# A change to a kernel

A Trainium2 kernel in raw Bass. Each change is traced through the code before it is run; then its result is given, and at the end why.

## The inputs

From the reference program:

~~~python
kernel_name = 'mk_gnn_preln_d1_gnn_r8_7db78e'
~~~

The reference program's inputs, by name, type and shape:

~~~text
x: float32 [6250, 64]
src: int32 [200000]
dst: int32 [200000]
edge_attr_64: float32 [200000, 64]
L0_gnn_Wq: float32 [3, 64, 64]
L0_gnn_bq: float32 [3, 64]
L0_gnn_Wk: float32 [3, 64, 64]
L0_gnn_bk: float32 [3, 64]
L0_gnn_Wv: float32 [3, 64, 64]
L0_gnn_bv: float32 [3, 64]
L0_gnn_We: float32 [3, 64, 64]
L0_gnn_Ws: float32 [3, 64, 64]
L0_gnn_bs: float32 [3, 64]
L0_gnn_ln_gamma: float32 [2, 64]
L0_gnn_ln_beta: float32 [2, 64]
~~~

## The kernel

This version passes the check below. Parts that the changes do not touch are left out, as marked.

~~~python
from contextlib import ExitStack
import numpy as np
import concourse.bass as bass
from concourse import mybir
F32 = mybir.dt.float32
I32 = mybir.dt.int32
ALU = mybir.AluOpType
ACT = mybir.ActivationFunctionType
AX = mybir.AxisListType.X
N, E, D, LAYERS = 6250, 200000, 64, 3
P = 128
EPS = 1e-5
BLOCKS = -(-N // P)
# ... lines 14 to 25 stand in the diff
NG = 7
GROUPS = BLOCKS // NG
# ... lines 28 to 35 stand in the diff
            return ctx.enter_context(nc.sbuf_tensor(name, shape, dt))
        def sem(name):
            return ctx.enter_context(nc.semaphore(name))
        iota_i = sb("iota_i", [P, STEPS], I32)
        iota_row = sb("iota_row", [P, STEPS])
# ... lines 41 to 103 stand in the diff
        work = sb("work", [P, BLOCKS, D])
        stat = sb("stat", [P, BLOCKS])
        spread = sb("spread", [P, BLOCKS])
        deviation = sb("deviation", [P, BLOCKS])
        inverse = sb("inverse", [P, BLOCKS])
# ... lines 109 to 116 stand in the diff
        wk_sb = sb("wk_sb", [D, ZW])
        wv_sb = sb("wv_sb", [2 * D, D])
        ws_sb = sb("ws_sb", [HW, D])
        wqk = sb("wqk", [D + 1, ZW])
        gamma_sb = sb("gamma_sb", [P, D])
        beta_sb = sb("beta_sb", [P, D])
        bank = [ctx.enter_context(nc.psum_tensor(f"bank{i}", [P, 512], F32)) for i in range(8)]
        dst_row, alpha_row = bank[0], bank[1]
# ... lines 125 to 168 stand in the diff
                sp.dma_start(wk_sb[:, :], w_keys[bass.ds(l, 1), :, :].rearrange("o a b -> (o a) b")).then_inc(weights_in, 16)
            def load_out_weights(l):
                sp.dma_start(wv_sb[:, :], w_values[bass.ds(l, 1), :, :].rearrange("o a b -> (o a) b")).then_inc(s_w, 16)
                sp.dma_start(ws_sb[:, :], w_skip[bass.ds(l, 1), :, :].rearrange("o a b -> (o a) b")).then_inc(s_w, 16)
            def load_norm(l):
                sp.dma_start(gamma_sb[:, :], gamma[bass.ds(l, 1), :].partition_broadcast(P)).then_inc(s_norm, 16)
                sp.dma_start(beta_sb[:, :], beta[bass.ds(l, 1), :].partition_broadcast(P)).then_inc(s_norm, 16)
            def store_h(l):
                sp.wait_ge(h_ready, l + 1)
                sp.dma_start(node_view(h_table), hx[:, :, 0:D]).then_inc(h_stored, 16)
                sp.wait_ge(qq_ready, (l + 1) * GROUPS)
# ... lines 180 to 215 stand in the diff
                load_out_weights(l)
                load_norm(l)
                sp.wait_ge(wqk_ready, l + 1)
                sp.sem_inc(passed_sp, 1)
                load_weights(l + 1)
                edge_phase(l)
# ... lines 222 to 224 left out
            sp.wait_ge(out_ready, 1)
            whole = N // P
            sp.dma_start(out[0:whole * P, :].rearrange("(b p) d -> p b d", p=P), work[:, 0:whole, :]).then_inc(s_out, 16)
            sp.dma_start(out[whole * P:N, :], work[0:N - whole * P, whole, :]).then_inc(s_out, 16)
            sp.wait_ge(s_out, 32)
        @block.gpsimd
# ... lines 231 to 253 stand in the diff
            return t.rearrange("p (o d) -> p o d", o=1).broadcast_to([P, BLOCKS, t.shape[1]])
        @block.vector
        def _(dve):
            V = nc.vector
            def chain(name, base=0):
                n = [0]
                def step(instruction):
                    n[0] += 1
# ... lines 262 to 337 stand in the diff
                did(V.tensor_scalar(spread[:, :], stat[:, :], 1.0 / D, None, ALU.mult))
                did(V.tensor_tensor(work[:, :, :], src, spread_over(spread[:, :], D), ALU.subtract))
                did(V.tensor_tensor(new[:, :, :], work[:, :, :], work[:, :, :], ALU.mult))
                did(V.tensor_reduce(stat[:, :], new[:, :, :], AX, ALU.add))
                V.tensor_scalar(spread[:, :], stat[:, :], 1.0 / D, EPS, ALU.mult, ALU.add).then_inc(variance_ready, 1)
                dve.wait_ge(deviation_ready, n + 1)
# ... lines 344 to 353 left out
                return finish
            def keep_qq(n):
                with dve.Fori(0, GROUPS) as g:
                    dve.wait_ge(qq_done, n * GROUPS + g + 1)
                    for k, i in enumerate(range(0, NG, 3)):
                        m = min(3, NG - i)
# ... lines 360 to 384 stand in the diff
                dve.wait_ge(barred_ready, g + 1)
                dve.wait_ge(alpha_row_ready, g + 1)
                dve.sem_inc(passed_dve, 1)
                V.tensor_tensor_reduce(masked[:, u % 2, :], alpha_row[:, 0:C], barred[:, u % 2, :], 1.0, LOW, ALU.add, ALU.max,
                                       max_step[:, u:u + 1]).then_inc(max_step_ready, 1)
                dve.wait_ge(less_before_ready, g + 1)
# ... lines 391 to 430 stand in the diff
                V.reciprocal(inverse[:, :], stat[:, :]).then_inc(weights_ready, 1)
                dve.wait_ge(weights_ready, l + 1)
                dve.sem_inc(passed_dve, 1)
                with dve.Fori(0, GROUPS) as g:
                    V.tensor_tensor(mean_g[:, :, :], u_all[:, bass.ds(g * NG, NG), 0:2 * D],
                                    spread_over(inverse[:, bass.ds(g * NG, NG)], 2 * D), ALU.mult).then_inc(mean_ready, 1)
# ... lines 437 to 452 left out
            did = chain(last_dve)
# ... lines 454 to 462 left out
        def _(act):
            A = nc.scalar
            def barred_of(g, u):
                act.wait_ge(at_node_ready, g + 1)
                A.activation(barred[:, u % 2, :], at_node[:, u % 2, :], ACT.Copy, bias=LOW, scale=-LOW)\
                    .then_inc(barred_ready, 1)
            def step(g, u, ahead=True):
                act.wait_ge(less_now_ready, g + 2)
                A.activation(prob_row[:, u % 2, :], masked[:, u % 2, :], ACT.Exp, bias=less_now[:, u:u + 1])\
                    .then_inc(prob_row_ready, 1)
# ... lines 473 to 490 stand in the diff
                A.activation(wqk[:, :], bank[7][0:D + 1, 0:ZW], ACT.Copy, scale=float(D) ** -0.5).then_inc(wqk_ready, 1)
                with act.Fori(0, GROUPS) as g:
                    A.activation(hx_g[:, :, 0:D + 1], hx[:, bass.ds(g * NG, NG), 0:D + 1], ACT.Copy).then_inc(hx_g_ready, 1)
                    act.wait_ge(qt_done, n * GROUPS + g + 1)
                    A.activation(ht[0:D + 1, 0:4, :], bank[0][0:D + 1, :].rearrange("p (i n) -> p i n", n=P), ACT.Copy)
                    A.activation(ht[0:D + 1, 4:NG, :], bank[1][0:D + 1, 0:(NG - 4) * P].rearrange("p (i n) -> p i n", n=P),
# ... lines 497 to 519 left out
            outputs(LAYERS - 1)
            act.wait_ge(shifted_ready, 1)
            A.activation(exps[:, :, :], work[:, :, :], ACT.Exp).then_inc(exp_ready, 1)
            act.wait_ge(sum_ready, 1)
            A.activation(deviation[:, :], spread[:, :], ACT.Ln).then_inc(log_ready, 1)
# ... lines 525 to 595 stand in the diff
                pe.wait_ge(wqk_ready, n + 1)
                pe.sem_inc(passed_pe, 1)
                with pe.Fori(0, GROUPS) as g:
                    pe.wait_ge(hx_g_ready, n * GROUPS + g + 1)
                    for i in range(NG):
                        last = T.transpose(bank[i // 4][0:D + 1, (i % 4) * P:(i % 4 + 1) * P],
# ... lines 602 to 604 left out
                    for i in range(NG):
                        last = product(bank[2 + i // 3][:, (i % 3) * ZW:(i % 3 + 1) * ZW], ht[0:D + 1, i, :], wqk[:, :])
                    last.then_inc(qq_done, 1)
                    pe.wait_ge(qq_ready, n * GROUPS + g + 1)
            def outputs(l):
                pe.wait_ge(s_w, (l + 1) * 32)
                pe.sem_inc(passed_pe, 1)
                with pe.Fori(0, GROUPS) as g:
                    pe.wait_ge(mean_ready, l * GROUPS + g + 1)
                    for i in range(NG):
                        last = T.transpose(bank[i // 4][:, (i % 4) * P:(i % 4 + 1) * P],
# ... lines 616 to 618 left out
                    for i in range(NG):
                        last = T.transpose(bank[2 + i // 4][0:HW, (i % 4) * P:(i % 4 + 1) * P],
# ... lines 621 to 624 left out
                    for i in range(NG):
                        product(bank[4][:, i * D:(i + 1) * D], zt[:, i, :], wv_sb[:, :], True, False)
                        last = product(bank[4][:, i * D:(i + 1) * D], ht[:, i, :], ws_sb[:, :], False, True)
# ... lines 628 to 636 left out
def kernel(x, src, dst, edge_attr_64, L0_gnn_Wq, L0_gnn_bq, L0_gnn_Wk, L0_gnn_bk, L0_gnn_Wv, L0_gnn_bv, L0_gnn_We,
# ... lines 638 to 641 left out
    src, dst, edge_attr = np.asarray(src), np.asarray(dst), np.asarray(edge_attr_64)
    wq, wk, wv, we, ws = map(np.asarray, (L0_gnn_Wq, L0_gnn_Wk, L0_gnn_Wv, L0_gnn_We, L0_gnn_Ws))
    bq, bk, bv, bs = (np.asarray(b)[:, None, :] for b in (L0_gnn_bq, L0_gnn_bk, L0_gnn_bv, L0_gnn_bs))
    def turned(a):
        return a.transpose(0, 2, 1)
    dst_padded = np.concatenate([dst, np.full(EPAD - E, FAR, dst.dtype)])
# ... lines 648 to 655 stand in the diff
        "w_values": np.concatenate([wv, we], axis=1),
        "w_skip": np.concatenate([ws, bs, bv], axis=1),
        "gamma": np.asarray(L0_gnn_ln_gamma),
        "beta": np.asarray(L0_gnn_ln_beta),
    }
# ... lines 661 to 665 left out
~~~

## The check

Each version is built for the chip and then run in the instruction-level simulator with its race detector on. The run must end, and the outputs must be finite and agree with the reference within bounds. A version can fail by a data race, a semaphore race, a deadlock, NaN or inf, wrong values, a read of memory that it has not written, or a refusal by the build. The simulator fills memory that was never written with NaN and refuses most reads of bytes that still belong to an earlier tile. The race detector takes semaphore waits and drains, with what follows from them, as order. Queue order serves between TensorE's matmuls and transposes, except in the row-tile case below; on another engine it does not order a compute instruction's write after an earlier compute instruction's read, whatever the distance. It also counts as data races, when nothing orders them, two engines on one PSUM bank and 32-partition quadrant, reads included; two matmuls from different row tiles of one tiling mode into one bank and quadrant; and two Pool instructions in which different Q7 cores both read or both write the same 16 partitions, the cores being counted from each operand's start partition. A wait on an engine's compute instruction covers its earlier compute instructions. Most reads of SBUF or PSUM bytes last written under another tensor's name are refused, padding included.

## Change 1, to the kernel above

~~~diff
--- before.py
+++ after.py
@@ -14,12 +14,17 @@
 NPAD = BLOCKS * P
 TILES = 4
 C = TILES * P
-LOG_C = C.bit_length() - 1
-SLOTS = 4
-STEPS = -(-(E // C + BLOCKS) // SLOTS) * SLOTS
-ROUNDS = STEPS // SLOTS
-SAMPLE = 32
-EPAD = P * BLOCKS * SAMPLE
+CHUNKS = 392
+SLOTS = 8
+ROUNDS = CHUNKS // SLOTS
+EPAD = CHUNKS * C
+ROWS = EPAD // P
+ROW_BLOCKS = -(-ROWS // P)
+CHUNK_BLOCKS = -(-CHUNKS // P)
+ROW_GROUPS = -(-ROW_BLOCKS // 4)
+STEPS = CHUNKS + BLOCKS - 1
+BODY = 4
+LATE = 4
 FAR = 1 << 20
 ZW = 2 * D + 1
 HW = D + 2
@@ -28,8 +33,8 @@
 LOW = -1e30
 NORM_OPS, MEAN_OPS = 7, 1
 LOWER = -1e35
-assert EPAD >= E + C and GROUPS * NG == BLOCKS
-def program(nc, x, ends, dst_rows, edge_attr, wq_t, w_keys, w_values, w_skip, gamma, beta, out):
+assert EPAD >= E and CHUNKS % SLOTS == 0 and STEPS % BODY == 0 and GROUPS * NG == BLOCKS
+def program(nc, x, src_rows, dst_rows, dst_last, edge_attr, wq_t, w_keys, w_values, w_skip, gamma, beta, out):
     h_table = nc.dram_tensor("h_table", (NPAD, D), F32).ap()
     with ExitStack() as ctx:
         def sb(name, shape, dt=F32):
@@ -41,63 +46,36 @@
         iota_pi = sb("iota_pi", [P, 1], I32)
         iota_p = sb("iota_p", [P, 1])
         ident = sb("ident", [P, P])
-        ones = sb("ones", [P, 1])
-        dst_all = sb("dst_all", [P, BLOCKS * SAMPLE], I32)
-        below = sb("below", [P, BLOCKS + 1, BLOCKS])
-        limits = sb("limits", [P, BLOCKS + 1])
-        limit_p = sb("limit_p", [P, 1])
-        coarse = sb("coarse", [P, BLOCKS + 1])
-        row_f = sb("row_f", [P, 1])
-        row_i = sb("row_i", [P, 1], I32)
-        window = sb("window", [P, SAMPLE], I32)
-        fine = sb("fine", [P, SAMPLE])
-        fine_n = sb("fine_n", [P, 1])
-        start_col = sb("start_col", [P, 1])
-        shift_a = sb("shift_a", [P, P])
-        shift_b = sb("shift_b", [P, P])
-        next_less = sb("next_less", [P, P])
-        less_prev = sb("less_prev", [P, P])
-        earlier = sb("earlier", [P, P])
-        n_edges = sb("n_edges", [P, 1])
-        end_col = sb("end_col", [P, 1])
-        end_step = sb("end_step", [P, 1])
-        n_i = sb("n_i", [P, 1], I32)
-        n_shifted = sb("n_shifted", [P, 1], I32)
-        n_steps = sb("n_steps", [P, 1])
-        first_step = sb("first_step", [P, 1])
-        base = sb("base", [P, 1])
-        base_step = sb("base_step", [P, 1])
-        begun = sb("begun", [P, STEPS])
-        left_f = sb("left_f", [1, STEPS])
-        left_i = sb("left_i", [1, STEPS], I32)
-        left_t = sb("left_t", [1, STEPS], I32)
-        left_n = sb("left_n", [1, STEPS])
-        step_tiles = sb("step_tiles", [1, STEPS], I32)
-        is_later = sb("is_later", [P, P])
-        at_f = sb("at_f", [1, STEPS])
-        at_c = sb("at_c", [1, STEPS])
-        step_edge = sb("step_edge", [1, STEPS], I32)
-        step_block = sb("step_block", [1, STEPS], I32)
+        rows_f = sb("rows_f", [P, 2, ROW_BLOCKS, P])
+        dst_f = sb("dst_f", [P, ROW_BLOCKS * P])
+        src_i = sb("src_i", [P, ROW_BLOCKS * P], I32)
+        last_i = sb("last_i", [P, CHUNK_BLOCKS], I32)
+        last_b = sb("last_b", [P, CHUNK_BLOCKS], I32)
+        last_f = sb("last_f", [P, CHUNK_BLOCKS])
+        chunk_i = sb("chunk_i", [P, CHUNK_BLOCKS], I32)
+        chunk_f = sb("chunk_f", [P, CHUNK_BLOCKS])
+        steps_to = sb("steps_to", [P, CHUNK_BLOCKS])
+        ones_pp = sb("ones_pp", [P, P])
+        at_chunk = sb("at_chunk", [P, STEPS])
+        step_chunk = sb("step_chunk", [1, STEPS], I32)
+        chunk_steps = sb("chunk_steps", [1, CHUNK_BLOCKS * P], I32)
         node_0 = sb("node_0", [P, STEPS])
         same = sb("same", [P, STEPS])
         cap = sb("cap", [P, STEPS])
-        pair = sb("pair", [P, SLOTS, TILES * 2], I32)
+        index = sb("index", [P, SLOTS, TILES], I32)
         z = sb("z", [P, SLOTS, TILES, ZW])
-        instead = sb("instead", [1, SLOTS * TILES], I32)
-        qq = sb("qq", [P, SLOTS, ZW])
-        rel = sb("rel", [P, SLOTS, TILES])
-        alpha = sb("alpha", [P, SLOTS, TILES])
+        rel = sb("rel", [P, BODY, TILES])
+        alpha = sb("alpha", [P, BODY, TILES])
         at_node = sb("at_node", [P, 2, C])
         barred = sb("barred", [P, 2, C])
         masked = sb("masked", [P, 2, C])
         prob_row = sb("prob_row", [P, 2, C])
         weigh = sb("weigh", [P, 2, TILES, P])
         scratch_z = sb("scratch_z", [P, TILES, ZW])
-        less_before = sb("less_before", [P, SLOTS])
-        max_step = sb("max_step", [P, SLOTS])
-        less_now = sb("less_now", [P, SLOTS])
-        rescale = sb("rescale", [P, SLOTS])
-        total = sb("total", [P, SLOTS, ZW])
+        less_before = sb("less_before", [P, BODY])
+        max_step = sb("max_step", [P, BODY])
+        less_now = sb("less_now", [P, BODY])
+        rescale = sb("rescale", [P, BODY])
         x_in = sb("x_in", [P, BLOCKS, D])
         hx = sb("hx", [P, BLOCKS, HW])
         new = sb("new", [P, BLOCKS, D])
@@ -109,8 +87,11 @@
         u_all = sb("u_all", [P, BLOCKS, ZW])
         mean_g = sb("mean_g", [P, NG, 2 * D])
         hx_g = sb("hx_g", [P, NG, HW])
-        exps = sb("exps", [P, BLOCKS, D])
+        exps = u_all[:, :, 0:D]
         qq_all = sb("qq_all", [P, BLOCKS, ZW])
+        rows_i = qq_all[:, :, :].rearrange("p b d -> p (b d)")[:, 0:2 * ROW_BLOCKS * P].bitcast(I32)\
+            .rearrange("p (k b e) -> p k b e", k=2, e=P)
+        over = work[:, :, :].rearrange("p b d -> p (b d)")[:, 0:CHUNK_BLOCKS * STEPS].rearrange("p (k s) -> p k s", s=STEPS)
         zt = sb("zt", [P, NG, P])
         ht = sb("ht", [HW, NG, P])
         wq_sb = sb("wq_sb", [D, D + 1])
@@ -125,44 +106,51 @@
         q_edge = [bank[2], bank[3]]
         sums = bank[4]
         weigh_t = bank[5]
-        s_x, s_dst, s_w, s_norm, weights_in = map(sem, (
-            "s_x", "s_dst", "s_w", "s_norm", "weights_in"))
-        s_iota, prep_dve, prep_dve2, coarse_ready, pe_prep = map(sem, (
-            "s_iota", "prep_dve", "prep_dve2", "coarse_ready", "pe_prep"))
-        row_ready, s_window, start_ready, n_steps_ready, base_ready = map(sem, (
-            "row_ready", "s_window", "start_ready", "n_steps_ready", "base_ready"))
-        begun_ready, base_step_ready, s_table, rel_ready, dst_row_ready = map(sem, (
-            "begun_ready", "base_step_ready", "s_table", "rel_ready", "dst_row_ready"))
-        at_node_ready, barred_ready, q_edge_ready, alpha_ready, alpha_row_ready = map(sem, (
-            "at_node_ready", "barred_ready", "q_edge_ready", "alpha_ready", "alpha_row_ready"))
-        max_step_ready, less_before_ready, less_now_ready, prob_row_ready, weigh_t_ready = map(sem, (
-            "max_step_ready", "less_before_ready", "less_now_ready", "prob_row_ready", "weigh_t_ready"))
-        tiles_ready, end_ready, end_step_ready, rescale_ready, weigh_ready = map(sem, (
-            "tiles_ready", "end_ready", "end_step_ready", "rescale_ready", "weigh_ready"))
-        sums_ready, total_ready, total_kept, norm_dve, variance_ready = map(sem, (
-            "sums_ready", "total_ready", "total_kept", "norm_dve", "variance_ready"))
-        deviation_ready, h_ready, h_stored, wqk_done, wqk_ready = map(sem, (
-            "deviation_ready", "h_ready", "h_stored", "wqk_done", "wqk_ready"))
-        qt_done, qt_ready, qq_done, qq_ready, mean_dve = map(sem, (
-            "qt_done", "qt_ready", "qq_done", "qq_ready", "mean_dve"))
-        mean_ready, weights_ready, hx_g_ready, hx_h_ready, zt_done = map(sem, (
-            "mean_ready", "weights_ready", "hx_g_ready", "hx_h_ready", "zt_done"))
-        zt_ready, ht_done, ht_ready, new_done, new_ready = map(sem, (
-            "zt_ready", "ht_done", "ht_ready", "new_done", "new_ready"))
-        last_dve, shifted_ready, exp_ready, sum_ready, log_ready = map(sem, (
-            "last_dve", "shifted_ready", "exp_ready", "sum_ready", "log_ready"))
-        out_ready, s_out = map(sem, (
-            "out_ready", "s_out"))
-        pair_loaded = [sem(f"pair_loaded{u}") for u in range(SLOTS)]
+        s_x, s_rows, s_last, rows_ready, rows_turned = map(sem, (
+            "s_x", "s_rows", "s_last", "rows_ready", "rows_turned"))
+        rows_kept, over_ready, steps_turned, table_dve, index_ready = map(sem, (
+            "rows_kept", "over_ready", "steps_turned", "table_dve", "index_ready"))
+        slot_free, chunk_ready, s_w, s_norm, weights_in = map(sem, (
+            "slot_free", "chunk_ready", "s_w", "s_norm", "weights_in"))
+        s_iota, prep_dve, pe_prep, s_table, rel_ready = map(sem, (
+            "s_iota", "prep_dve", "pe_prep", "s_table", "rel_ready"))
+        dst_row_ready, at_node_ready, barred_ready, q_edge_ready, alpha_ready = map(sem, (
+            "dst_row_ready", "at_node_ready", "barred_ready", "q_edge_ready", "alpha_ready"))
+        alpha_row_ready, max_step_ready, less_before_ready, less_now_ready, prob_row_ready = map(sem, (
+            "alpha_row_ready", "max_step_ready", "less_before_ready", "less_now_ready", "prob_row_ready"))
+        weigh_t_ready, rescale_ready, weigh_ready, sums_ready, total_ready = map(sem, (
+            "weigh_t_ready", "rescale_ready", "weigh_ready", "sums_ready", "total_ready"))
+        norm_dve, variance_ready, deviation_ready, h_ready, h_stored = map(sem, (
+            "norm_dve", "variance_ready", "deviation_ready", "h_ready", "h_stored"))
+        wqk_done, wqk_ready, qt_done, qt_ready, qq_done = map(sem, (
+            "wqk_done", "wqk_ready", "qt_done", "qt_ready", "qq_done"))
+        qq_ready, mean_dve, mean_ready, weights_ready, hx_g_ready = map(sem, (
+            "qq_ready", "mean_dve", "mean_ready", "weights_ready", "hx_g_ready"))
+        hx_h_ready, zt_done, zt_ready, ht_done, ht_ready = map(sem, (
+            "hx_h_ready", "zt_done", "zt_ready", "ht_done", "ht_ready"))
+        new_done, new_ready, last_dve, shifted_ready, exp_ready = map(sem, (
+            "new_done", "new_ready", "last_dve", "shifted_ready", "exp_ready"))
+        sum_ready, log_ready, out_ready, s_out = map(sem, (
+            "sum_ready", "log_ready", "out_ready", "s_out"))
         edge_loaded = [sem(f"edge_loaded{u}") for u in range(SLOTS)]
         h_loaded = [sem(f"h_loaded{u}") for u in range(SLOTS)]
         passed_sp, passed_pool, passed_dve, passed_pe = map(sem, ("passed_sp", "passed_pool", "passed_dve", "passed_pe"))
         block = ctx.enter_context(nc.Block())
+        def block_of(s, c):
+            return (s - c).with_bounds(min_val=0, max_val=BLOCKS - 1)
         def node_view(t):
             return t.rearrange("(b p) d -> p b d", p=P)
         @block.sync
         def _(sp):
-            sp.dma_start(dst_all[:, :], dst_rows.rearrange("(p k) c -> p (k c)", p=P)).then_inc(s_dst, 16)
+            whole = ROWS // P
+            for k, rows in enumerate((dst_rows, src_rows)):
+                sp.dma_start(rows_i[:, k, 0:whole, :], rows[0:whole * P, :].rearrange("(b p) e -> p b e", p=P)).then_inc(s_rows, 16)
+                sp.dma_start(rows_i[0:ROWS - whole * P, k, whole, :], rows[whole * P:ROWS, :]).then_inc(s_rows, 16)
+            whole = CHUNKS // P
+            sp.wait_ge(s_last, 1)
+            sp.dma_start(last_i[:, 0:whole], dst_last[0:whole * P, :].rearrange("(k p) o -> p (k o)", p=P),
+                         allow_slow_non_contiguous=True).then_inc(s_last, 16)
+            sp.dma_start(last_i[0:CHUNKS - whole * P, whole:whole + 1], dst_last[whole * P:CHUNKS, :]).then_inc(s_last, 16)
             sp.dma_start(x_in[:, :, :], node_view(x)).then_inc(s_x, 16)
             def load_weights(l):
                 sp.dma_start(wq_sb[:, :], wq_t[bass.ds(l, 1), :, :].rearrange("o a b -> (o a) b")).then_inc(weights_in, 16)
@@ -180,36 +168,31 @@
                 sp.sem_inc(passed_sp, 1)
                 sp.wait_ge(h_stored, (l + 1) * 16)
                 sp.sem_inc(passed_sp, 1)
-            def load_step(s, u):
-                at = sp.value_load(step_edge[0:1, bass.ds(s, 1)], min_val=0, max_val=E)
-                b = sp.value_load(step_block[0:1, bass.ds(s, 1)], min_val=0, max_val=BLOCKS - 1)
-                sp.dma_start(pair[:, u, :].rearrange("p (k o) -> p k o", o=2), ends[bass.ds(at, C), :].rearrange("(k p) o -> p k o", p=P))\
-                    .then_inc(pair_loaded[u], 16)
-                sp.dma_start(z[:, u, :, D:2 * D], edge_attr[bass.ds(at, C), :].rearrange("(k p) d -> p k d", p=P))\
+            def load_chunk(l, c, u):
+                sp.sem_inc(slot_free, 1)
+                sp.dma_start(z[:, u, :, D:2 * D], edge_attr[bass.ds(c * C, C), :].rearrange("(k p) d -> p k d", p=P))\
                     .then_inc(edge_loaded[u], 16)
-                sp.dma_start(qq[:, u, :], qq_all[:, bass.ds(b, 1), :].rearrange("p o d -> p (o d)"))\
-                    .then_inc(edge_loaded[u], 16)
-            def keep_total(l, s, u):
-                b = sp.value_load(step_block[0:1, bass.ds(s, 1)], min_val=0, max_val=BLOCKS - 1)
-                sp.wait_ge(total_ready, l * STEPS + s + 2)
-                sp.wait_ge(total_kept, (l * STEPS + s + SLOTS) * 16)
-                sp.dma_start(u_all[:, bass.ds(b, 1), :].rearrange("p o d -> p (o d)"), total[:, u, :])\
-                    .then_inc(total_kept, 16)
+            def tell_chunk(n, u):
+                sp.wait_ge(edge_loaded[u], n * 16)
+                sp.sem_inc(passed_sp, 1)
+                sp.wait_ge(h_loaded[u], n * 16 * TILES)
+                sp.sem_inc(chunk_ready, 1)
             def edge_phase(l):
                 for u in range(SLOTS):
-                    load_step(u, u)
+                    load_chunk(l, u, u)
+                for u in range(SLOTS - LATE):
+                    tell_chunk(l * ROUNDS + 1, u)
                 with sp.Fori(0, ROUNDS - 1) as r:
                     for u in range(SLOTS):
-                        s = r * SLOTS + u
-                        keep_total(l, s, u)
-                        load_step(s + SLOTS, u)
-                for u in range(SLOTS):
-                    s = STEPS - SLOTS + u
-                    keep_total(l, s, u)
+                        c = r * SLOTS + u
+                        steps = sp.value_load(chunk_steps[0:1, bass.ds(c, 1)], min_val=1, max_val=STEPS)
+                        sp.wait_ge(sums_ready, l * STEPS + steps)
+                        load_chunk(l, c + SLOTS, u)
+                        late = u + SLOTS - LATE
+                        tell_chunk(l * ROUNDS + r + 1 + late // SLOTS, late % SLOTS)
+                for u in range(SLOTS - LATE, SLOTS):
+                    tell_chunk((l + 1) * ROUNDS, u)
             load_weights(0)
-            sp.wait_ge(total_ready, 1)
-            for u in range(SLOTS):
-                sp.dma_start(u_all[:, u, :], total[:, u, :]).then_inc(total_kept, 16)
             sp.wait_ge(s_table, 1)
             store_h(0)
             with sp.Fori(0, LAYERS - 1) as l:
@@ -231,23 +214,20 @@
         def _(pool):
             pool.iota(iota_i[:, :], [[1, STEPS]], base=0, channel_multiplier=0).then_inc(s_iota, 1)
             pool.iota(iota_pi[:, :], [[0, 1]], base=0, channel_multiplier=1).then_inc(s_iota, 1)
-            pool.wait_ge(row_ready, 1)
-            pool.indirect_dma_start(window[0:BLOCKS + 1, :], None, dst_rows[:, :],
-                                    bass.IndirectOffsetOnAxis(ap=row_i[0:BLOCKS + 1, 0:1], axis=0)).then_inc(s_window, 16)
-            pool.wait_ge(tiles_ready, 1)
+            pool.iota(chunk_i[:, :], [[P, CHUNK_BLOCKS]], base=0, channel_multiplier=1).then_inc(s_iota, 1)
+            pool.wait_ge(rows_kept, 2 * ROW_GROUPS)
             with pool.Fori(0, LAYERS) as l, pool.Fori(0, ROUNDS) as r:
+                pool.tensor_copy(index[:, :, :], src_i[:, bass.ds(r * SLOTS * TILES, SLOTS * TILES)]
+                                 .rearrange("p (u j) -> p u j", u=SLOTS)).then_inc(index_ready, 1)
+                pool.wait_ge(index_ready, l * ROUNDS + r + 1)
+                pool.sem_inc(passed_pool, 1)
                 for u in range(SLOTS):
-                    pool.wait_ge(pair_loaded[u], (l * ROUNDS + r + 1) * 16)
+                    pool.wait_ge(slot_free, l * CHUNKS + r * SLOTS + u + 1)
                     pool.sem_inc(passed_pool, 1)
-                    tiles = pool.value_load(step_tiles[0:1, bass.ds(r * SLOTS + u, 1)], min_val=0, max_val=TILES)
                     for j in range(TILES):
-                        with pool.If(tiles > j):
-                            pool.indirect_dma_start(z[:, u, j, 0:D], None, h_table[:, :],
-                                                    bass.IndirectOffsetOnAxis(ap=pair[:, u, 2 * j:2 * j + 1], axis=0))\
-                                .then_inc(h_loaded[u], 16)
-                        with pool.Else():
-                            pool.dma_start(instead[0:1, u * TILES + j:u * TILES + j + 1], pair[0:1, u, 0:1])\
-                                .then_inc(h_loaded[u], 16)
+                        pool.indirect_dma_start(z[:, u, j, 0:D], None, h_table[:, :],
+                                                bass.IndirectOffsetOnAxis(ap=index[:, u, j:j + 1], axis=0))\
+                            .then_inc(h_loaded[u], 16)
         def spread_over(t, n):
             return t.rearrange("p (b o) -> p b o", o=1).broadcast_to([t.shape[0], t.shape[1], n])
         def per_block(t):
@@ -262,76 +242,46 @@
                     instruction.then_inc(name, 1)
                     dve.wait_ge(name, base + n[0])
                 return step
-            B1 = BLOCKS + 1
             did = chain(prep_dve)
-            V.memset(z[:, :, :, :], 1.0)
+            V.memset(last_i[:, :], FAR).then_inc(s_last, 1)
+            V.memset(z[:, :, :, 2 * D:ZW], 1.0)
             V.memset(hx[:, :, D:HW], 1.0)
-            V.memset(total[:, :, :], 0.0).then_inc(total_ready, 1)
+            V.memset(u_all[:, :, :], 0.0).then_inc(total_ready, 1)
             V.memset(less_now[:, :], -LOW).then_inc(less_now_ready, 1)
-            V.memset(ones[:, :], 1.0)
-            dve.wait_ge(s_iota, 2)
+            V.memset(ones_pp[:, :], 1.0)
+            dve.wait_ge(s_iota, 3)
             V.tensor_copy(iota_row[:, :], iota_i[:, :])
+            V.tensor_copy(chunk_f[:, :], chunk_i[:, :])
             did(V.tensor_copy(iota_p[:, :], iota_pi[:, :]))
-            V.tensor_scalar(limits[:, :], iota_row[:, 0:B1], float(P), None, ALU.mult)
-            V.tensor_scalar(limit_p[:, :], iota_p[:, :], float(P), None, ALU.mult)
-            V.tensor_scalar(shift_a[:, :], iota_row[:, 0:P], 1.0, None, ALU.add)
-            V.tensor_scalar(shift_b[:, :], iota_row[:, 0:P], -1.0, None, ALU.add)
-            V.tensor_scalar(earlier[:, :], iota_row[:, 0:P], iota_p[:, 0:1], None, ALU.is_gt)
-            did(V.tensor_scalar(ident[:, :], iota_row[:, 0:P], iota_p[:, 0:1], None, ALU.is_equal))
-            V.tensor_scalar(next_less[:, :], shift_a[:, :], iota_p[:, 0:1], None, ALU.is_equal)
-            V.tensor_scalar(less_prev[:, :], shift_b[:, :], iota_p[:, 0:1], None, ALU.is_equal)
-            did(V.tensor_scalar(is_later[:, :], iota_p[:, 0:1].broadcast_to([P, P]), 0.0, float(P), ALU.is_gt, ALU.mult))
-            V.tensor_tensor(next_less[:, :], next_less[:, :], ident[:, :], ALU.subtract)
-            V.tensor_tensor(less_prev[:, :], ident[:, :], less_prev[:, :], ALU.subtract)
-            dve.wait_ge(s_dst, 16)
-            samples = dst_all[:, :].rearrange("p (m c) -> p c m", c=SAMPLE)[:, 0:1, :]
-            did(V.tensor_tensor(below[:, :, :], samples.broadcast_to([P, B1, BLOCKS]),
-                                spread_over(limits[:, :], BLOCKS), ALU.is_lt))
-            V.tensor_reduce(coarse[:, :], below[:, :, :], AX, ALU.add).then_inc(coarse_ready, 1)
-            dve.wait_ge(pe_prep, 1)
-            did(V.tensor_scalar(row_f[0:B1, :], bank[0][0:B1, 0:1], -1.0, 0.0, ALU.add, ALU.max))
-            V.tensor_copy(row_i[0:B1, :], row_f[0:B1, :]).then_inc(row_ready, 1)
-            dve.wait_ge(s_window, 16)
-            did(V.tensor_scalar(fine[0:B1, :], window[0:B1, :], limit_p[0:B1, 0:1], None, ALU.is_lt))
-            did(V.tensor_reduce(fine_n[0:B1, :], fine[0:B1, :], AX, ALU.add))
-            V.scalar_tensor_tensor(start_col[0:B1, :], row_f[0:B1, :], float(SAMPLE), fine_n[0:B1, :],
-                                   ALU.mult, ALU.add).then_inc(start_ready, 1)
-            dve.wait_ge(pe_prep, 2)
-            did(V.tensor_scalar(n_edges[0:BLOCKS, :], bank[1][0:BLOCKS, 0:1], float(C - 1), None, ALU.add))
-            did(V.tensor_copy(n_i[0:BLOCKS, :], n_edges[0:BLOCKS, :]))
-            did(V.tensor_scalar(n_shifted[0:BLOCKS, :], n_i[0:BLOCKS, :], LOG_C, None, ALU.arith_shift_right))
-            V.tensor_scalar(n_steps[0:BLOCKS, :], n_shifted[0:BLOCKS, :], 1.0, None, ALU.max).then_inc(n_steps_ready, 1)
-            dve.wait_ge(pe_prep, 3)
-            did(V.tensor_copy(first_step[0:BLOCKS, :], bank[2][0:BLOCKS, 0:1]))
-            V.scalar_tensor_tensor(base[0:BLOCKS, :], first_step[0:BLOCKS, :], -float(C), start_col[0:BLOCKS, :],
-                                   ALU.mult, ALU.add).then_inc(base_ready, 1)
-            V.tensor_tensor(end_col[0:BLOCKS, :], n_edges[0:BLOCKS, :], start_col[0:BLOCKS, :], ALU.add).then_inc(end_ready, 1)
-            V.tensor_scalar(begun[0:BLOCKS, :], iota_row[0:BLOCKS, :], first_step[0:BLOCKS, 0:1], None,
-                            ALU.is_ge).then_inc(begun_ready, 1)
-            dve.wait_ge(pe_prep, 4)
-            V.tensor_copy(base_step[0:BLOCKS, :], bank[3][0:BLOCKS, 0:1]).then_inc(base_step_ready, 1)
-            V.tensor_scalar(at_c[:, :], iota_row[0:1, :], float(C), None, ALU.mult).then_inc(prep_dve2, 1)
-            dve.wait_ge(pe_prep, 5)
-            V.tensor_copy(end_step[0:BLOCKS, :], bank[6][0:BLOCKS, 0:1]).then_inc(end_step_ready, 1)
-            dve.wait_ge(pe_prep, 6)
-            dve.wait_ge(prep_dve2, 1)
-            did(V.tensor_tensor(at_f[:, :], bank[4][0:1, 0:STEPS], at_c[:, :], ALU.add))
-            did(V.tensor_scalar(at_c[:, :], at_f[:, :], float(E), None, ALU.min))
-            V.tensor_copy(step_edge[:, :], at_c[:, :])
-            dve.wait_ge(pe_prep, 7)
-            did(V.tensor_copy(node_0[:, :], bank[5][:, 0:STEPS]))
-            did(V.tensor_scalar(at_f[:, :], node_0[0:1, :], 1.0 / P, None, ALU.mult))
-            V.tensor_copy(step_block[:, :], at_f[:, :]).then_inc(s_table, 1)
+            V.tensor_scalar(ident[:, :], iota_row[:, 0:P], iota_p[:, 0:1], None, ALU.is_equal)
+            whole = ROWS // P
+            dve.wait_ge(s_rows, 64)
+            V.memset(rows_f[:, :, whole, :], 0.0).then_inc(table_dve, 1)
+            V.tensor_copy(rows_f[:, :, 0:whole, :], rows_i[:, :, 0:whole, :])
+            dve.wait_ge(table_dve, 1)
+            V.tensor_copy(rows_f[0:ROWS - whole * P, :, whole, :], rows_i[0:ROWS - whole * P, :, whole, :]).then_inc(rows_ready, 1)
+            dve.wait_ge(s_last, 33)
+            did(V.tensor_scalar(last_b[:, :], last_i[:, :], P.bit_length() - 1, None, ALU.arith_shift_right))
+            did(V.tensor_scalar(last_f[:, :], last_b[:, :], float(BLOCKS - 1), 1.0, ALU.min, ALU.add))
+            did(V.tensor_tensor(steps_to[:, :], last_f[:, :], chunk_f[:, :], ALU.add))
+            for k in range(CHUNK_BLOCKS):
+                last = V.tensor_scalar(over[:, k, :], iota_row[:, :], steps_to[:, k:k + 1], None, ALU.is_ge)
+            last.then_inc(over_ready, 1)
+            dve.wait_ge(steps_turned, 1)
+            did(V.tensor_copy(at_chunk[:, :], bank[7][:, 0:STEPS]))
+            V.tensor_copy(step_chunk[:, :], at_chunk[0:1, :])
+            V.tensor_copy(chunk_steps[:, :], bank[6][0:1, 0:CHUNK_BLOCKS * P]).then_inc(s_table, 1)
+            did(V.tensor_tensor(same[:, :], iota_row[:, :], at_chunk[:, :], ALU.subtract))
+            did(V.tensor_scalar(node_0[:, :], same[:, :], float(P), None, ALU.mult))
             did(V.tensor_tensor(same[:, 1:STEPS], node_0[:, 1:STEPS], node_0[:, 0:STEPS - 1], ALU.is_equal))
             V.memset(cap[:, 0:1], -LOWER)
             did(V.tensor_scalar(cap[:, 1:STEPS], same[:, 1:STEPS], 2 * LOWER, -LOWER, ALU.mult, ALU.add))
-            dve.wait_ge(pe_prep, 8)
-            did(V.tensor_tensor(left_f[:, :], bank[6][0:1, 0:STEPS], at_c[:, :], ALU.subtract))
-            did(V.tensor_scalar(left_n[:, :], left_f[:, :], float(P - C), None, ALU.add))
-            did(V.tensor_copy(left_i[:, :], left_n[:, :]))
-            did(V.tensor_scalar(left_t[:, :], left_i[:, :], P.bit_length() - 1, None, ALU.arith_shift_right))
-            did(V.tensor_scalar(left_f[:, :], left_t[:, :], 0.0, float(TILES), ALU.max, ALU.min))
-            V.tensor_copy(step_tiles[:, :], left_f[:, :]).then_inc(tiles_ready, 1)
+            for k, kept in enumerate((dst_f, src_i)):
+                for b in range(ROW_GROUPS):
+                    m = min(4, ROW_BLOCKS - 4 * b) * P
+                    dve.wait_ge(rows_turned, k * ROW_GROUPS + b + 1)
+                    V.tensor_copy(kept[:, 4 * b * P:4 * b * P + m], bank[b % 4][:, 0:m]).then_inc(rows_kept, 1)
+            dve.wait_ge(rows_kept, 2 * ROW_GROUPS)
             def norm(n, norms_done, src, finish):
                 did = chain(norm_dve, norms_done)
                 did(V.tensor_reduce(stat[:, :], src, AX, ALU.add))
@@ -360,25 +310,27 @@
                         last = V.tensor_copy(qq_all[:, bass.ds(g * NG + i, m), :],
                                              bank[2 + k][:, 0:m * ZW].rearrange("p (i d) -> p i d", i=m))
                     last.then_inc(qq_ready, 1)
-            def rel_of(l, r, s, u):
-                dve.wait_ge(pair_loaded[u], (l * ROUNDS + r + 1) * 16)
-                dst = pair[:, u, :].rearrange("p (j c) -> p j c", c=2)[:, :, 1]
-                V.tensor_scalar(rel[:, u, :], dst, node_0[:, bass.ds(s, 1)], None, ALU.subtract).then_inc(rel_ready, 1)
+            def chunk_of(s):
+                return dve.value_load(step_chunk[0:1, bass.ds(s, 1)], min_val=0, max_val=CHUNKS - 1)
+            def rel_of(s, u, c):
+                V.tensor_scalar(rel[:, u, :], dst_f[:, bass.ds(c * TILES, TILES)], node_0[:, bass.ds(s, 1)], None,
+                                ALU.subtract).then_inc(rel_ready, 1)
             def at_node_of(l, s, u):
                 dve.wait_ge(dst_row_ready, l * STEPS + s + 1)
                 V.tensor_scalar(at_node[:, u % 2, :], dst_row[:, 0:C], iota_p[:, 0:1], None, ALU.is_equal)\
                     .then_inc(at_node_ready, 1)
-            def alpha_of(l, r, s, u):
-                dve.wait_ge(edge_loaded[u], (l * ROUNDS + r + 1) * 32)
-                dve.wait_ge(h_loaded[u], (l * ROUNDS + r + 1) * 16 * TILES)
+            def alpha_of(l, s, u, c):
+                dve.wait_ge(chunk_ready, l * CHUNKS + c + 1)
+                slot = c % SLOTS
                 for j in range(TILES):
                     if j % 2 == 0:
                         dve.wait_ge(q_edge_ready, (l * STEPS + s) * TILES + j + 2)
-                    last = V.tensor_tensor_reduce(scratch_z[:, j, :], q_edge[j // 2][:, (j % 2) * 256:(j % 2) * 256 + ZW], z[:, u, j, :],
-                                                  1.0, 0.0, ALU.mult, ALU.add, alpha[:, u, j:j + 1])
+                    last = V.scalar_tensor_tensor(scratch_z[:, j, :], q_edge[j // 2][:, (j % 2) * 256:(j % 2) * 256 + ZW], 1.0,
+                                                  z[:, bass.ds(slot, 1), j, :].rearrange("p o d -> p (o d)"),
+                                                  ALU.mult, ALU.mult, accum_out=alpha[:, u, j:j + 1])
                 last.then_inc(alpha_ready, 1)
             def maximum_of(l, s, u):
-                g, before = l * STEPS + s, (u - 1) % SLOTS
+                g, before = l * STEPS + s, (u - 1) % BODY
                 dve.wait_ge(less_now_ready, g + 1)
                 V.tensor_scalar(less_before[:, u:u + 1], less_now[:, before:before + 1], cap[:, bass.ds(s, 1)], None, ALU.max)\
                     .then_inc(less_before_ready, 1)
@@ -391,40 +343,45 @@
                 dve.wait_ge(max_step_ready, g + 1)
                 V.scalar_tensor_tensor(less_now[:, u:u + 1], max_step[:, u:u + 1], -1.0, less_before[:, u:u + 1],
                                        ALU.mult, ALU.min).then_inc(less_now_ready, 1)
-            def total_of(l, s, u):
+            def total_of(l, s, u, c):
                 g = l * STEPS + s
-                dve.wait_ge(total_kept, (g + 1) * 16)
+                b = block_of(s, c)
+                block_sums = u_all[:, bass.ds(b, 1), :].rearrange("p o d -> p (o d)")
                 dve.wait_ge(rescale_ready, g + 1)
                 dve.wait_ge(total_ready, g + 1)
+                dve.sem_inc(passed_dve, 1)
                 dve.wait_ge(sums_ready, g + 1)
-                V.scalar_tensor_tensor(total[:, u, :], total[:, (u - 1) % SLOTS, :], rescale[:, u:u + 1], sums[:, 0:ZW],
+                V.scalar_tensor_tensor(block_sums, block_sums, rescale[:, u:u + 1], sums[:, 0:ZW],
                                        ALU.mult, ALU.add).then_inc(total_ready, 1)
-            def step(l, r, s, u, rel2=True, ahead=True, total1=True):
-                v, w = (u + 1) % SLOTS, (u + 2) % SLOTS
+            def step(l, s, u, chunk, rel2=True, ahead=True, total1=True):
                 if rel2:
-                    rel_of(l, r + (u + 2) // SLOTS, s + 2, w)
+                    rel_of(s + 2, (u + 2) % BODY, chunk[2])
                 maximum_of(l, s, u)
                 if ahead:
-                    at_node_of(l, s + 1, v)
+                    at_node_of(l, s + 1, (u + 1) % BODY)
                 if total1:
-                    total_of(l, s - 1, (u - 1) % SLOTS)
+                    total_of(l, s - 1, (u - 1) % BODY, chunk[-1])
                 if ahead:
-                    alpha_of(l, r + (u + 1) // SLOTS, s + 1, v)
+                    alpha_of(l, s + 1, (u + 1) % BODY, chunk[1])
             def edge_phase(l):
-                rel_of(l, 0, 0, 0)
-                rel_of(l, 0, 1, 1)
+                chunk = {i: chunk_of(i) for i in (0, 1, 2)}
+                rel_of(0, 0, chunk[0])
+                rel_of(1, 1, chunk[1])
                 at_node_of(l, 0, 0)
-                alpha_of(l, 0, 0, 0)
-                step(l, 0, 0, 0, total1=False)
-                with dve.Fori(0, ROUNDS - 1) as r:
-                    for i in range(1, SLOTS + 1):
-                        step(l, r + i // SLOTS, r * SLOTS + i, i % SLOTS)
-                for u in range(1, SLOTS):
-                    step(l, ROUNDS - 1, STEPS - SLOTS + u, u, rel2=u < SLOTS - 2, ahead=u < SLOTS - 1)
-                total_of(l, STEPS - 1, SLOTS - 1)
+                alpha_of(l, 0, 0, chunk[0])
+                step(l, 0, 0, chunk, total1=False)
+                with dve.Fori(0, STEPS // BODY - 1) as r:
+                    for i in range(1, BODY + 1):
+                        s = r * BODY + i
+                        step(l, s, i % BODY, {i: chunk_of(s + i) for i in (-1, 1, 2)})
+                for u in range(1, BODY):
+                    s = STEPS - BODY + u
+                    near = {i: chunk_of(s + i) for i in (-1, 1, 2) if s + i < STEPS}
+                    step(l, s, u, near, rel2=u < BODY - 2, ahead=u < BODY - 1)
+                total_of(l, STEPS - 1, BODY - 1, chunk_of(STEPS - 1))
             def outputs(l):
                 did = chain(mean_dve, l * MEAN_OPS)
-                dve.wait_ge(total_kept, ((l + 1) * STEPS + SLOTS) * 16)
+                dve.wait_ge(total_ready, (l + 1) * STEPS + 1)
                 weight = u_all[:, :, 2 * D:ZW].rearrange("p b o -> p (b o)")
                 V.tensor_scalar(hx[:, :, D + 1:HW].rearrange("p b o -> p (b o)"), weight, 0.0, None, ALU.is_gt)
                 did(V.tensor_scalar(stat[:, :], weight, 1e-30, None, ALU.max))
@@ -473,18 +430,18 @@
                 A.activation(rescale[:, u:u + 1], less_before[:, u:u + 1], ACT.Exp, bias=less_now[:, u:u + 1], scale=-1.0)\
                     .then_inc(rescale_ready, 1)
                 if ahead:
-                    barred_of(g + 1, (u + 1) % SLOTS)
+                    barred_of(g + 1, (u + 1) % BODY)
                 act.wait_ge(weigh_t_ready, g + 1)
                 A.activation(weigh[:, u % 2, :, :], weigh_t[:, 0:C].rearrange("p (j n) -> p j n", n=P), ACT.Copy)\
                     .then_inc(weigh_ready, 1)
             def edge_phase(l):
                 barred_of(l * STEPS, 0)
                 step(l * STEPS, 0)
-                with act.Fori(0, ROUNDS - 1) as r:
-                    for i in range(1, SLOTS + 1):
-                        step(l * STEPS + r * SLOTS + i, i % SLOTS)
-                for u in range(1, SLOTS):
-                    step(l * STEPS + STEPS - SLOTS + u, u, u < SLOTS - 1)
+                with act.Fori(0, STEPS // BODY - 1) as r:
+                    for i in range(1, BODY + 1):
+                        step(l * STEPS + r * BODY + i, i % BODY)
+                for u in range(1, BODY):
+                    step(l * STEPS + STEPS - BODY + u, u, u < BODY - 1)
             def make_qq(n):
                 act.wait_ge(h_ready, n + 1)
                 act.wait_ge(wqk_done, n + 1)
@@ -525,71 +482,77 @@
         @block.tensor
         def _(pe):
             T = nc.tensor
-            B1 = BLOCKS + 1
             def product(out, left, right, start=True, stop=True):
                 return T.matmul(out, left, right, start=start, stop=stop)
-            pe.wait_ge(coarse_ready, 1)
-            product(bank[0][0:B1, 0:1], coarse[:, :], ones[:, :]).then_inc(pe_prep, 1)
-            pe.wait_ge(start_ready, 1)
-            product(bank[1][0:BLOCKS, 0:1], next_less[0:B1, 0:BLOCKS], start_col[0:B1, :]).then_inc(pe_prep, 1)
-            pe.wait_ge(n_steps_ready, 1)
-            product(bank[2][0:BLOCKS, 0:1], earlier[0:BLOCKS, 0:BLOCKS], n_steps[0:BLOCKS, :]).then_inc(pe_prep, 1)
-            pe.wait_ge(base_ready, 1)
-            product(bank[3][0:BLOCKS, 0:1], less_prev[0:BLOCKS, 0:BLOCKS], base[0:BLOCKS, :]).then_inc(pe_prep, 1)
-            pe.wait_ge(end_ready, 1)
-            product(bank[6][0:BLOCKS, 0:1], less_prev[0:BLOCKS, 0:BLOCKS], end_col[0:BLOCKS, :]).then_inc(pe_prep, 1)
-            pe.wait_ge(base_step_ready, 1)
-            pe.wait_ge(begun_ready, 1)
-            product(bank[4][0:1, 0:STEPS], base_step[0:BLOCKS, :], begun[0:BLOCKS, :]).then_inc(pe_prep, 1)
-            product(bank[5][:, 0:STEPS], is_later[0:BLOCKS, :], begun[0:BLOCKS, :]).then_inc(pe_prep, 1)
-            pe.wait_ge(end_step_ready, 1)
-            product(bank[6][0:1, 0:STEPS], end_step[0:BLOCKS, :], begun[0:BLOCKS, :]).then_inc(pe_prep, 1)
+            pe.wait_ge(over_ready, 1)
+            for k in range(CHUNK_BLOCKS):
+                product(bank[6][0:1, k * P:(k + 1) * P], steps_to[:, k:k + 1], ident[:, :])
+            for k in range(CHUNK_BLOCKS):
+                last = product(bank[7][:, 0:STEPS], ones_pp[:, :], over[:, k, :], k == 0, k == CHUNK_BLOCKS - 1)
+            last.then_inc(steps_turned, 1)
+            for k in range(2):
+                for b in range(ROW_GROUPS):
+                    if k:
+                        pe.wait_ge(rows_kept, b + 1)
+                    for i in range(4 * b, min(4 * b + 4, ROW_BLOCKS)):
+                        last = T.transpose(bank[b % 4][:, (i % 4) * P:(i % 4 + 1) * P], rows_f[:, k, i, :], ident[:, :])
+                    last.then_inc(rows_turned, 1)
+            pe.wait_ge(rows_kept, 2 * ROW_GROUPS)
+            def chunk_of(s):
+                return pe.value_load(step_chunk[0:1, bass.ds(s, 1)], min_val=0, max_val=CHUNKS - 1)
             def dst_row_of(g, u):
                 pe.wait_ge(rel_ready, g + 1)
                 for j in range(TILES):
                     last = T.transpose(dst_row[:, j * P:(j + 1) * P], rel[:, u, j:j + 1].broadcast_to([P, P]), ident[:, :])
                 last.then_inc(dst_row_ready, 1)
-            def q_edge_of(l, r, g, u):
+            def q_edge_of(g, u, b):
                 pe.wait_ge(at_node_ready, g + 1)
-                pe.wait_ge(edge_loaded[u], (l * ROUNDS + r + 1) * 32)
+                pe.sem_inc(passed_pe, 1)
                 for j in range(TILES):
-                    product(q_edge[j // 2][:, (j % 2) * 256:(j % 2) * 256 + ZW],
-                            at_node[:, u % 2, j * P:(j + 1) * P], qq[:, u, :]).then_inc(q_edge_ready, 1)
+                    product(q_edge[j // 2][:, (j % 2) * 256:(j % 2) * 256 + ZW], at_node[:, u % 2, j * P:(j + 1) * P],
+                            qq_all[:, bass.ds(b, 1), :].rearrange("p o d -> p (o d)")).then_inc(q_edge_ready, 1)
             def alpha_row_of(g, u):
                 pe.wait_ge(alpha_ready, g + 1)
                 for j in range(TILES):
                     last = T.transpose(alpha_row[:, j * P:(j + 1) * P], alpha[:, u, j:j + 1].broadcast_to([P, P]), ident[:, :])
                 last.then_inc(alpha_row_ready, 1)
-            def sums_of(g, u):
+            def sums_of(g, u, c):
                 pe.wait_ge(weigh_ready, g + 1)
+                slot = c % SLOTS
                 for j in range(TILES):
-                    last = product(sums[:, 0:ZW], weigh[:, u % 2, j, :], z[:, u, j, :], j == 0, j == TILES - 1)
+                    last = product(sums[:, 0:ZW], weigh[:, u % 2, j, :],
+                                   z[:, bass.ds(slot, 1), j, :].rearrange("p o d -> p (o d)"), j == 0, j == TILES - 1)
                 last.then_inc(sums_ready, 1)
-            def step(l, r, s, u, dst_row2=True, ahead=True, sums1=True):
+            def step(l, s, u, chunk, dst_row2=True, ahead=True, sums1=True):
                 g = l * STEPS + s
                 alpha_row_of(g, u)
                 if sums1:
-                    sums_of(g - 1, (u - 1) % SLOTS)
+                    sums_of(g - 1, (u - 1) % BODY, chunk[-1])
                 if ahead:
-                    q_edge_of(l, r + (u + 1) // SLOTS, g + 1, (u + 1) % SLOTS)
+                    q_edge_of(g + 1, (u + 1) % BODY, block_of(s + 1, chunk[1]))
                 pe.wait_ge(prob_row_ready, g + 1)
                 for j in range(TILES):
                     last = T.transpose(weigh_t[:, j * P:(j + 1) * P], prob_row[:, u % 2, j * P:(j + 1) * P], ident[:, :])
                 last.then_inc(weigh_t_ready, 1)
                 if dst_row2:
-                    dst_row_of(g + 2, (u + 2) % SLOTS)
+                    dst_row_of(g + 2, (u + 2) % BODY)
             def edge_phase(l):
+                chunk = {i: chunk_of(i) for i in (0, 1)}
                 dst_row_of(l * STEPS, 0)
-                q_edge_of(l, 0, l * STEPS, 0)
+                q_edge_of(l * STEPS, 0, 0)
                 dst_row_of(l * STEPS + 1, 1)
-                step(l, 0, 0, 0, sums1=False)
-                with pe.Fori(0, ROUNDS - 1) as r:
-                    for i in range(1, SLOTS + 1):
-                        step(l, r + i // SLOTS, r * SLOTS + i, i % SLOTS)
-                for u in range(1, SLOTS):
-                    step(l, ROUNDS - 1, STEPS - SLOTS + u, u, dst_row2=u < SLOTS - 2, ahead=u < SLOTS - 1)
+                step(l, 0, 0, chunk, sums1=False)
+                with pe.Fori(0, STEPS // BODY - 1) as r:
+                    for i in range(1, BODY + 1):
+                        s = r * BODY + i
+                        step(l, s, i % BODY, {i: chunk_of(s + i) for i in (-1, 1)})
+                for u in range(1, BODY):
+                    s = STEPS - BODY + u
+                    step(l, s, u, {i: chunk_of(s + i) for i in (-1, 1) if s + i < STEPS}, dst_row2=u < BODY - 2, ahead=u < BODY - 1)
+                chunk = chunk_of(STEPS - 1)
                 pe.wait_ge(total_ready, (l + 1) * STEPS)
-                sums_of(l * STEPS + STEPS - 1, SLOTS - 1)
+                pe.sem_inc(passed_pe, 1)
+                sums_of(l * STEPS + STEPS - 1, BODY - 1, chunk)
             def make_qq(n):
                 pe.wait_ge(weights_in, (n + 1) * 32)
                 product(bank[7][0:D + 1, 0:ZW], wq_sb[:, :], wk_sb[:, :]).then_inc(wqk_done, 1)
@@ -648,8 +611,9 @@
     src_padded = np.concatenate([src, np.zeros(EPAD - E, src.dtype)])
     laid = {
         "x": np.concatenate([np.asarray(x), np.zeros((NPAD - N, D), np.float32)]),
-        "ends": np.stack([src_padded, dst_padded], axis=1),
-        "dst_rows": dst_padded.reshape(-1, SAMPLE),
+        "src_rows": src_padded.reshape(ROWS, P),
+        "dst_rows": dst_padded.reshape(ROWS, P),
+        "dst_last": dst_padded[C - 1::C, None],
         "edge_attr": np.concatenate([edge_attr, np.zeros((EPAD - E, D), np.float32)]),
         "wq_t": np.concatenate([turned(wq), turned(bq)], axis=2),
         "w_keys": np.concatenate([turned(wk), turned(we), turned(bk)], axis=2),
~~~

### Trace

1. The diff, hunk by hunk.
- Constants: CHUNKS 392, SLOTS 8, ROUNDS 49, EPAD 200704, ROWS 1568, ROW_BLOCKS 13, CHUNK_BLOCKS 4, ROW_GROUPS 4, STEPS 440, BODY 4, LATE 4.
- Buffers: old prep tables, `pair`, `qq`, `total` go. `rows_f`, `dst_f`, `src_i`, `last_*`, `steps_to`, `at_chunk`, `step_chunk`, `chunk_steps`, `index` come. `exps` becomes a view of `u_all`, `rows_i` of `qq_all`, `over` of `work`.
- Semaphores: `slot_free`, `chunk_ready`, `index_ready`, `rows_*`, `s_last` and others.
- SP: input loads, `load_chunk`, `tell_chunk`.
- Pool: third iota, `index` copy each round, unconditional gathers.
- DVE: new tables; `total_of` updates `u_all`; `alpha_of` uses `accum_out`.
- ACT: BODY replaces SLOTS.
- PE: banks 6 and 7 for tables, transposes in banks 0 to 3, direct `qq_all` and dynamic `z` reads.
- Host: `src_rows`, `dst_rows`, `dst_last`.

2. Sizes. 392*512 = 200704, at least 200000; 440 % 4 = 0; 392 % 8 = 0. `over` needs 4*440 = 1760 of 3136 words. `rows_i` needs 3328 of 6321. SBUF comes to about 198.5 kB per partition against about 212,800 usable bytes, a margin of about 14 kB. Space closes.

3. Does the step table come out right? `steps_to` = chunk + min(last >> 7, 48) + 1. Chunk 391 has last FAR, so 391+49 = 440 = STEPS. Entries 392 to 511 keep the memset FAR and give at least 441, never reached by `is_ge` for s up to 439. `at_chunk[s]` counts finished chunks; block = s - chunk, from 0 at s=0 to 48 at s=439. Values are right.

4. `s_last`: the memset adds 1, SP waits for 1, then issues two DMAs of 16, and DVE waits for 33. Only the memset can meet the first wait. The Trainium skill's DMA page advises a dedicated semaphore at 0 on first DMA use; this breaks that advice, yet the counts are unambiguous. A small refusal risk stays.

5. Row tables. Block 12 holds 32 rows: memset of `rows_f[:, :, 12, :]`, wait `table_dve` 1, then copy of partitions 0:32. No unwritten byte of `rows_i` is read. PE waits `over_ready`, later in DVE order than the `rows_ready` copy, so `rows_f` and `ident` are covered. For k=1, PE rewrites bank b only after `rows_kept >= b+1`. Banks 6 and 7 are read by DVE before `rows_kept` 8, which PE awaits before reusing bank 7. Later `qq_all` and `work` writes by DVE follow `steps_turned`, which covers the earlier reads. All closed.

6. Layout: the transpose gives column = row number, so tile 4c+j of `dst_f` and `src_i` matches `edge_attr` "(k p) d -> p k d". `z` has D:2D from SP, 0:D from the gathers and 2D from the memset; every column is written.

7. Chunk flow. Prologue: 8 loads, `slot_free` = 8, then chunks 0 to 3 told. Trip c: wait for sums of chunk c, load c+8, tell c+4. c=0: slot 4, n=1. c=4: late=8, slot 0, n=2, chunk 8. c=383: chunk 387, slot 3, n=49. The tail tells 388 to 391. DVE looks ahead one step for `z`, at most chunk c+1 before sums of c end, and c+3 is already told. No cycle. `slot_free` adds 8+384 = 392 per layer, matching `l * CHUNKS + r * SLOTS + u + 1`.

8. Reuse of a `z` slot: SP waits `sums_ready >= l*STEPS + steps`, the last PE read of chunk c; the DVE alpha read precedes it through `alpha_ready` and `prob_row_ready`. `h_loaded[u]` for the old chunk was awaited by SP before `slot_free` for the new one, so the waits are unambiguous.

9. Pool: is `index` safe to overwrite? Each round begins with `pool.tensor_copy(index[:, :, :], src_i...)`, writing all eight slots of the only copy. Each gather reads `index[:, u, j:j + 1]` as its offset. The wait on `index_ready` follows the copy, so it orders copy before gathers (read after write), not gathers before the next copy.

10. What does Pool know at the copy of round r=1? Its last wait was `slot_free >= 8`, met in SP's prologue before any `h_loaded` wait. So the round 0 gathers have no completion known at Pool when the copy for round 1 overwrites their offsets. For a middle round, r=20: the last wait was `slot_free` for chunk 159, posted by SP at c=151, after telling c+3 = 154. Gathers of chunks 155 to 159 (slots 3 to 7) are unconfirmed. The copy at r=20 writes `index[:, 3:8, :]` regardless. At a layer boundary, r=0 of l=1, the copy again follows the last gathers without a new wait.

11. Does the queue close this? The check says queue order outside TensorE does not order a compute instruction's write after an earlier compute instruction's read. The Trainium skill's GPSIMD page says consecutive Pool instructions are no barrier between Q7 cores. Its DMA page has two Q7 cores generating descriptors. No line orders the pair. The old code refilled `pair` only after `total_ready`, which implied that the gathers were done; that protection left with `pair`. One reservation: whether the detector records the offset operand as a read is not shown.

12. `total_of`: waits `rescale_ready`, `total_ready >= g+1` and `sums_ready`, then updates `u_all` in place. A new block has cap 1e35, so rescale is exp of a huge negative, 0, and the old contents are finite (memset first). The final count (l+1)*440+1 matches. PE overwrites bank 4 for g after `alpha_ready` g+2, later in DVE order than the total of g-1; for the last step of a layer it waits for `total_ready` instead. Closed.

13. Loop ends: DVE reaches s=436 in the loop with chunk_of(438); the tail at s=437 reads 439, and 438 and 439 filter by `< STEPS`. `exps` overwrites `u_all` after `shifted_ready`, past the DVE reads. `scalar_tensor_tensor` takes one PSUM input and one SBUF input, which is legal. `step_chunk` and `chunk_steps` are written before `s_table` or `rows_kept` lets other engines load them.

14. Weighing. The tables, counts and slot flow hold. The one uncovered pair is the `index` rewrite against earlier gathers' offset reads, present from round 1 on every schedule. The mixed use of `s_last` is a lesser risk. The forecast is a data race on `index`, with doubt over how the offset read is tracked.

Verdict before the run: it fails with a data race (chance of passing: 36 in 100).

### Result

The version failed with a data race.

~~~text
RaceCondition: Single-core race (core 0)
WRITE(index) without proper synchronization with prior op READ(index) that updates h_loaded0 to 16, but this WRITE only waited on h_loaded0 >= 0.
Prior Instruction I-831 :  PL DMACopy out=[dt.float32@z_set:[[4128, 128], [1, 64]]] in=[dt.float32@h_table_set:[[64, 6272], [1, 64]], dt.int32@index_set:[[32, 128], [1, 1]], R[Pool_last_index_829]] queue=qPoolDynamic mode=Copy oob_is_err=True cce_op=AluOpType.bypass single_packet=False ant_dge_precooked=False  update:S[h_loaded0]+=16
Current Instruction I-804 :  PL TensorCopy out=[dt.int32@index_set:[[32, 128], [1, 32]]] in=[dt.int32@src_i_set:R[Pool_tmp_811][[1664, 128], [1, 32]]]  update:S[index_ready]++1
~~~

## Trying a fix

Step 10 of the trace found this fault. The WRITE is the `tensor_copy` into `index`, I-804; the prior READ is gather I-831, which takes its offset from `index` and adds 16 to `h_loaded0`. The copy had waited only for `h_loaded0 >= 0`.

~~~diff
--- before.py
+++ after.py
@@ -218,10 +218,10 @@
             pool.wait_ge(rows_kept, 2 * ROW_GROUPS)
             with pool.Fori(0, LAYERS) as l, pool.Fori(0, ROUNDS) as r:
-                pool.tensor_copy(index[:, :, :], src_i[:, bass.ds(r * SLOTS * TILES, SLOTS * TILES)]
-                                 .rearrange("p (u j) -> p u j", u=SLOTS)).then_inc(index_ready, 1)
-                pool.wait_ge(index_ready, l * ROUNDS + r + 1)
-                pool.sem_inc(passed_pool, 1)
                 for u in range(SLOTS):
                     pool.wait_ge(slot_free, l * CHUNKS + r * SLOTS + u + 1)
+                    pool.sem_inc(passed_pool, 1)
+                    pool.tensor_copy(index[:, u, :], src_i[:, bass.ds((r * SLOTS + u) * TILES, TILES)])\
+                        .then_inc(index_ready, 1)
+                    pool.wait_ge(index_ready, l * CHUNKS + r * SLOTS + u + 1)
                     pool.sem_inc(passed_pool, 1)
                     for j in range(TILES):
~~~

Each copy now writes one slot after its `slot_free` wait. SP posts that count only after `tell_chunk` saw all four gathers of the slot's previous chunk land, also across layers. `index_ready` rises 392 times a layer, matching its new wait. No wait cycle and no space are added. The risks are eight register-held slices on Pool and a later fault that the first one hid; both weigh less than the closed order. Chance of passing: 77 in 100.

The patched version passed the check.

The run confirms that the ordered `index` rewrite passes the check; the patched version was not run on a chip. The patch cures the fault. It keeps the slot flow and all prefetched chunks, but gives up the single eight-slot copy per round: offsets are now copied only after a slot's `slot_free` wait, so that copy is no longer done ahead of that wait.

## Why change 1 failed

The deciding rule is the check's, and the result extends it to gathers: queue order outside TensorE does not order a compute instruction's write after an earlier compute instruction's or gather's read. An offset operand is such a read, so its rewrite needs a wait or an explicit drain with the gather's completion behind it. Before the change SP refilled `pair` only after the `total_ready` wait in `keep_total`. Chip harm is unclear: Q7 cores can run ahead of one another, but when a gather finishes reading its offsets is not shown here.

The trace in hindsight. The forecast before the run was right. Steps 9 and 10 hold and decided it, the r=20 count included. The result settles step 11's reservation: the detector does record the offset operand as a read. Step 4's doubt about `s_last` did not come true: the build let this version through to the simulator, and the patched version passed with `s_last` unchanged; that says nothing about the chip. Step 13's ordering of `exps` after the last reads of `u_all` rests partly on left-out lines.

To carry over. When gather offsets lie in a buffer that is rewritten, trace from each rewrite back to a wait or an explicit drain that implies completion of the earlier gathers from those bytes; a slot-free count helps only if what its producer waited for or drained before posting it, directly or through another engine, implies that those gathers had completed.
